# A change to a kernel

A Trainium2 kernel in raw Bass. Each change is traced through the code before it is run; then its result is given, and at the end why.

## The inputs

From the reference program:

~~~python
kernel_name = 'mk_seq_preln_d1_jaxref_r4_06a885'
_drawn_inputs = setup_inputs
def setup_inputs(seed: int=0):
    np.random.seed(seed)
    _w = jnp.asarray
    def _L0_attn_setup():
        import jax, jax.numpy as jnp
        import numpy as np
        D_MODEL = 256
        H = 4
        DK = 128
        DV = 64
        EPS = 1e-05
        SCALE = DK ** (-0.5)
        def _delta_rule(q, k, v, beta):
            b = q.shape[0]
            qt = jnp.moveaxis(q, 1, 0)
            kt = jnp.moveaxis(k, 1, 0)
            vt = jnp.moveaxis(v, 1, 0)
            bt = jnp.moveaxis(beta, 1, 0)
            S0 = jnp.zeros((b, H, DK, DV), q.dtype)
            def step(S, inp):
                q_t, k_t, v_t, b_t = inp
                pred = jnp.einsum('bhk,bhkv->bhv', k_t, S)
                delta = (v_t - pred) * b_t[..., None]
                S = S + k_t[..., :, None] * delta[..., None, :]
                o_t = jnp.einsum('bhk,bhkv->bhv', q_t, S)
                return (S, o_t)
            _, o = jax.lax.scan(step, S0, (qt, kt, vt, bt))
            return jnp.moveaxis(o, 0, 1)
        key = jax.random.key(seed)
        ks = jax.random.split(key, 8)
        w = lambda k, i, o: jax.random.normal(k, (i, o), jnp.float32) * 2.0 ** (-2.5) * (6.0 / (i + o)) ** 0.5 * 2
        return {'x': jax.random.normal(ks[0], (2, 1024, D_MODEL), jnp.float32), 'Wq': w(ks[1], D_MODEL, H * DK), 'Wk': w(ks[2], D_MODEL, H * DK), 'Wv': w(ks[3], D_MODEL, H * DV), 'Wb': w(ks[4], D_MODEL, H), 'Wg': w(ks[5], D_MODEL, H * DV), 'Wo': w(ks[6], H * DV, D_MODEL), 'norm_w': jnp.ones((DV,), jnp.float32)}
    _L0_attn_in = _L0_attn_setup()
    def _L0_ffn_setup():
        import jax, jax.numpy as jnp
        import numpy as np
        B, S, D, E, K = (4, 512, 256, 8, 2)
        H = 4 * D
        key = jax.random.key(seed)
        k0, k1, k2, k3 = jax.random.split(key, 4)
        x = jax.random.normal(k0, (B, S, D), dtype=jnp.float32)
        router_w = jax.random.normal(k1, (E, D), dtype=jnp.float32) * 0.02
        w1 = jax.random.normal(k2, (E, H, D), dtype=jnp.float32) * 0.02
        w2 = jax.random.normal(k3, (E, D, H), dtype=jnp.float32) * 0.02
        return {'x': x, 'router_w': router_w, 'w1': w1, 'w2': w2}
    _L0_ffn_in = _L0_ffn_setup()
    _d = {'L0_attn_x': _L0_attn_in['x'], 'L0_attn_Wq': _L0_attn_in['Wq'], 'L0_attn_Wk': _L0_attn_in['Wk'], 'L0_attn_Wv': _L0_attn_in['Wv'], 'L0_attn_Wb': _L0_attn_in['Wb'], 'L0_attn_Wg': _L0_attn_in['Wg'], 'L0_attn_Wo': _L0_attn_in['Wo'], 'L0_attn_norm_w': _L0_attn_in['norm_w'], 'L0_ffn_router_w': _L0_ffn_in['router_w'], 'L0_ffn_w1': _L0_ffn_in['w1'], 'L0_ffn_w2': _L0_ffn_in['w2']}
    _x0 = _d['L0_attn_x']
    _d['L0_attn_x'] = jax.random.normal(jax.random.fold_in(jax.random.key(seed), 1), (8, 512, 256), dtype=_x0.dtype)
    del _x0
    return _d
def setup_inputs(seed=0):
    import zlib
    import numpy as np
    out = dict(_drawn_inputs(seed))
    spreads = {'L0_attn_norm_w': (1.0, 0.2)}
    factors = {}
    for name, (base, spread) in spreads.items():
        noise = np.random.default_rng([zlib.crc32(name.encode()), seed]).standard_normal(out[name].shape)
        drawn = base * np.exp(spread * noise) if base else spread * noise
        out[name] = jnp.asarray(drawn.astype(out[name].dtype))
    for name, factor in factors.items():
        out[name] = (out[name] * factor).astype(out[name].dtype)
    return out
~~~

## The kernel

This version passes the check below. Parts that the changes do not touch are left out, as marked.

~~~python
import concourse.bass as bass
from concourse import mybir
from contextlib import ExitStack
P = 128
B, N, D = 8, 512, 256
H, DK, DV = 4, 128, 64
E, HID = 8, 1024
T = B * N // P
C = N // P
G = T // C
KC = D // P
KH = HID // P
# ... lines 13 to 41 left out
XR = 8
# ... lines 43 to 58 left out
def build(nc, x, wq, wk, wvg, wb, wo, norm_w, router, w1, w2, eye, fconst, iconst, out):
# ... lines 60 to 62 left out
    with ctx:
        def sb(name, shape, dt=fp32):
            return ctx.enter_context(nc.sbuf_tensor(name, shape, dt))
        def sem(name):
            return ctx.enter_context(nc.semaphore(name))
# ... lines 68 to 76 left out
        wb_s = sb("wb_s", [P, 2, KC, H], fp16)
# ... lines 78 to 112 left out
        x_s = sb("x_s", [P, XR, D])
# ... lines 114 to 123 left out
        S = sb("S", [P, 2, H, DV])
# ... lines 125 to 164 left out
        base = sb("base", [P, E])
        xnT_flat = rest[:, 0:2 * D].bitcast(fp32)
        e_units, e_cum, e_prev, e_offset, e_hop, e_count, e_count_i, e_units_i, e_rows = [xnT_flat[:, E * n:E * (n + 1)] for n in range(9)]
        e_count_i, e_units_i = e_count_i.bitcast(i32), e_units_i.bitcast(i32)
        e_passed, e_hops = [xnT_flat[:, 16 * E + n * FIRST * E:16 * E + (n + 1) * FIRST * E].rearrange("p (t e) -> p t e", e=E) for n in range(2)]
        S_flat = S[:, :, :, :].rearrange("p q h n -> p (q h n)")
        units, cum, prev, offset, hop, units_i = [S_flat[:, 2 * E * n:2 * E * (n + 1)].rearrange("p (n e) -> p n e", n=2) for n in range(6)]
        taken, count, count_i, pad_row = [S_flat[:, E * n:E * (n + 1)] for n in range(12, 16)]
        units_i, count_i, pad_row = units_i.bitcast(i32), count_i.bitcast(i32), pad_row.bitcast(i32)
        others = ENTRIES - FIRST
        tab_rows = S_flat[:, 16 * E:16 * E + others]
        gs_flat = gs[:, :, :, :].rearrange("p r h n -> p (r h n)")
        passed, hops = [gs_flat[:, n * others * E:(n + 1) * others * E].rearrange("p (t e) -> p t e", e=E) for n in range(2)]
        def row_pair(flat):
            return flat[:, 0:2 * RW].rearrange("p (a n) -> p a n", a=2)
        Lh_flat = Lh[:, :, :, :].rearrange("p r h n -> p (r h n)").bitcast(fp32)
        Vp_flat = Vp[:, :, :, :].rearrange("p r h n -> p (r h n)")
        x_flat = x_s[:, :, :].rearrange("p r n -> p (r n)")
        xg = [row_pair(x_flat), row_pair(Lh_flat), row_pair(Vp_flat), rowA[:, 2 * C:2 * C + 2, :]]
        hhi = late[:, 0:2 * KH * PE_TOK].rearrange("p (s m n) -> p s m n", s=2, m=KH)
        x_f = late[:, 2 * KH * PE_TOK:2 * half].rearrange("p (s k n) -> p s k n", s=4, k=KC)
        xTh, xTl = x_f[:, 0:2, :, :], x_f[:, 2:4, :, :]
        yrow = rest.bitcast(fp32).rearrange("p (q a n) -> p q a n", q=2, a=2)
        hf = kq_wvg[:, 0:2 * RING * 4 * H * P // 3].bitcast(fp32).rearrange("p (m n) -> p m n", m=4)
        kpat_flat = KpAT[:, :, :, :, :].rearrange("p a s h n -> p (a s h n)")
        hlo = kpat_flat[:, 0:4 * 512].bitcast(fp16).rearrange("p (s m n) -> p s m n", s=2, m=KH)
        w2_late = [wqk[:, :, :, :, :].rearrange("p a v k n -> p (a v k n)").rearrange("p (e v n) -> p e v n", v=2, n=D),
                   kq_wvg[:, 2 * 4 * H * P:].rearrange("p (e v n) -> p e v n", v=2, n=D)]
        wvg_flat = kq_wvg[:, RING * 4 * H * P:].bitcast(fp32)
        def at_slot(k):
            return kpat_flat[:, k * PIECE:(k + 1) * PIECE]
        late_in = [wst[:, :], at_slot(0), at_slot(1), wvg_flat[:, 0:PIECE], wvg_flat[:, PIECE:2 * PIECE], at_slot(2), at_slot(5), wst[:, :]]
        yidx = sb("yidx", [P, 4, 2], i32)
        gate = sb("gate", [P, 2, 2])
        gsel = sb("gsel", [P, 2, 2])
        PS = [ctx.enter_context(nc.psum_tensor(f"ps{i}", [P, 512], fp32)) for i in range(5)]
        two = ctx.enter_context(nc.psum_tensor("ps56", [P, 1024], fp32))
        PS += [two[:, 0:512], two[:, 512:1024], ctx.enter_context(nc.psum_tensor("ps7", [P, 512], fp32))]
        def heads(ap, n):
            return ap.rearrange("p (h n) -> p h n", h=n)
        p_y = [heads(PS[q][:, 0:256], H) for q in range(2)]
        p_x = [heads(PS[q][:, 0:256], H) for q in range(2)]
        p_xt = [heads(PS[q][:, 256:512], H) for q in range(2)]
        p_kv = PS[2][:, :]
        p_o = heads(PS[3][:, 0:256], H)
        p_p = heads(PS[4][:, 0:256], H)
        p_u = heads(PS[4][:, 256:512], H)
        p_q = heads(PS[5][:, :], H)
        p_kT = heads(PS[5][:, :], H)
        p_gram = [PS[5 + a][:, :].rearrange("p (h a n) -> p h a n", h=2, a=2) for a in range(2)]
        p_gram_all = two[:, :].rearrange("p (h a n) -> p h a n", h=H, a=2)
# ... lines 216 to 222 stand in the diff
        p_xn2T = PS[7][:, 0:256]
        p_lg = PS[7][:, 0:E]
        p_gT = PS[0][:, :].rearrange("p (k n) -> p k n", k=KC)
        p_h = [PS[1 + m] for m in range(4)]
        p_yo = [PS[5 + a][:, :].rearrange("p (v n) -> p v n", v=2) for a in range(2)]
        s_fc = sem("small_constants_loaded")
        s_ident = sem("identity_loaded")
        s_tri = sem("triangles_loaded")
        s_wb = sem("wb_loaded")
        s_mask = sem("level_masks_loaded")
        s_router = sem("router_loaded")
        s_normw_in = sem("norm_weight_loaded")
        s_wload = [sem(f"{n}_loaded") for n in ("wk", "wq", "wvg", "wo")]
        s_wsh = sem("attention_weight_hi")
        s_wsl = sem("attention_weight_lo")
        s_normw = sem("norm_weight_scaled")
        s_x = [sem(f"x_loaded{c}") for c in range(XR)]
        s_x1out = [sem(f"x1_stored{c}") for c in range(XR)]
        s_w = sem("w_loaded")
        s_late = [sem(f"late_w_loaded{k}") for k in range(1, LATE - 1)]
        s_whi = sem("w_hi_ready")
        s_wlo = sem("w_lo_ready")
        s_init = sem("buffers_initialised")
        s_half_y = sem("last_tile_first_half_product")
        s_half_row = sem("last_tile_first_half_rows")
        s_Yi = sem("y_identity")
        s_rs = sem("pool_rsqrt")
        s_xn = sem("xn_ready")
        s_xnTp = sem("xnT_in_psum")
        s_xnTs = sem("xnT_hi_in_sbuf")
        s_xnTl = sem("xnT_lo_in_sbuf")
        s_bps = sem("beta_in_psum")
        s_kps = sem("k_in_psum")
        s_ksq = sem("k_squared")
        s_eb = sem("exp_beta_ready")
        s_karg = sem("k_scale_argument")
        s_kscale = sem("k_scale_ready")
        s_vscale = sem("v_scale_ready")
        s_kp = sem("kprime_ready")
        s_kTp = sem("kT_in_psum")
        s_kTs = sem("kT_hi_in_sbuf")
        s_kTl = sem("kT_lo_in_sbuf")
        s_qps = sem("qT_in_psum")
        s_qs = sem("qT_hi_in_sbuf")
        s_ql = sem("qT_lo_in_sbuf")
        s_vgps = sem("v_g_in_psum")
        s_th = sem("tanh_g_ready")
        s_gs = sem("v_and_gate_ready")
        s_gram = sem("gram_in_psum")
        s_nL = sem("neg_l_ready")
        s_Lh = sem("l_hi_ready")
        s_Ll = sem("l_lo_ready")
        s_AT = sem("masked_scores_ready")
# ... lines 276 to 301 left out
        s_oTl = sem("oT_lo_in_sbuf")
        s_wops = sem("attention_out_in_psum")
        s_res = sem("attention_residual_ready")
# ... lines 305 to 310 left out
        s_xn2Ts = sem("xn2T_in_sbuf")
        s_lgps = sem("logits_in_psum")
        s_lg = sem("logits_ready")
# ... lines 314 to 345 left out
        def done(eng, s, n, per=1, k=None):
            if n >= 0:
                eng.wait_ge(s, per * min(n, T - 1) + (per if k is None else k))
# ... lines 349 to 382 left out
        def _(sp):
            def load_x(n):
                if not 0 <= n < T:
                    return
                done(sp, s_xn2, n - XR)
                if n >= XR:
                    sp.wait_ge(s_x1out[n % XR], 16 * (n // XR))
                sp.dma_start(x_s[:, n % XR, :], x[row_tile(n), :, :]).then_inc(s_x[n % XR], 16)
# ... lines 391 to 395 left out
            def store(n):
                if not 0 <= n < T:
                    return
                done(sp, s_res, n)
                r = row_tile(n)
                sp.dma_start(out[r * P:(r + 1) * P, :], x_s[:, n % XR, :]).then_inc(s_x1out[n % XR], 16)
# ... lines 402 to 407 left out
            def next_x(n):
                if n >= XR // 2:
# ... lines 410 to 475 left out
            for c in range(3):
                sp.wait_ge(s_x1out[c], 16 * (T // XR))
            done(sp, s_xn2, T - XR + 2)
# ... lines 479 to 516 left out
        def _(pool):
# ... lines 518 to 634 left out
            for c in range(XR):
                pool.wait_ge(s_x1out[c], 16 * (T // XR))
# ... lines 637 to 668 left out
        def _(act):
            def evac(dst, src, scale=1.0):
                return act.activation(dst, src, ACT.Copy, scale=scale)
            def ln1(n):
# ... lines 673 to 677 left out
                act.activation(xn[:, :], x_s[:, n % XR, :], ACT.Identity, bias=r[:, 1:2], scale=r[:, 0:1]).then_inc(s_xn, 1)
            def ln2(n):
# ... lines 680 to 688 left out
                act.activation(rowA[:, g % RG * C + n % C, 0:D], x_s[:, n % XR, :], ACT.Identity, bias=r[:, 1:2], scale=r[:, 0:1]).then_inc(s_xn2, 1)
# ... lines 690 to 705 left out
            def beta_exp(n):
                if not 0 <= n < T:
                    return
                done(act, s_karg, n - 1)
                done(act, s_bps, n)
                act.activation(eb[:, :], p_beta, ACT.Exp, scale=-1.0 / A_SCALE).then_inc(s_eb, 1)
# ... lines 712 to 735 left out
            def x_evac(n, lev):
# ... lines 737 to 743 left out
                evac(changed(n % RING, lev), PS[q][:, :].rearrange("p (w n s) -> p w n s", w=2, s=1 << lev)).then_inc(s_xup[q], 1)
# ... lines 745 to 787 left out
            def xn2T_evac(n):
# ... lines 789 to 792 left out
                evac(xn2T[:, :, :].rearrange("p k n -> p (k n)"), p_xn2T).then_inc(s_xn2Ts, 1)
            def logits_copy(n):
# ... lines 795 to 798 left out
                evac(logits[:, n % C, :], p_lg).then_inc(s_lg, 1)
# ... lines 800 to 807 left out
                else:
                    n = PIECE // D
                    dst, src = w2_s[:, at * n:(at + 1) * n, 0, :], wst[:, :].rearrange("p (m n) -> p m n", n=D)
                evac(dst, src, W_SCALE)
            def scale_piece(j):
                if not 0 <= j < EARLY:
                    return
                evac(wst[:, :], wst[:, :], W_SCALE).then_inc(s_whi, 1)
            def weight_hi(n, dst, src, scale=A_SCALE):
                act.wait_ge(s_wload[n], 16)
                evac(dst, src, scale).then_inc(s_wsh, 1)
            def route_exp(n):
                if not 0 <= n < T or n % C < C - 1:
                    return
                act.wait_ge(s_rd, n // C + 1)
                act.activation(r8[1][:, :, :], r8[0][:, :, :], ACT.Exp).then_inc(s_rexp, 1)
            def next_ln1(n):
                if n > 1:
                    ln1(n)
            def next_xnT_evac(n):
                if n > 0:
                    xnT_evac(n)
            act.dma_start(wk_in, wk.rearrange("(k p) n -> p k n", p=P)).then_inc(s_wload[0], 16)
            act.dma_start(wvg_in, wvg.rearrange("(k p) n -> p k n", p=P)).then_inc(s_wload[2], 16)
            ln1(0)
            act.wait_ge(s_wb, 16)
            evac(wb_s[:, 0, :, :], wb_in[:, :, :], A_SCALE)
            weight_hi(0, wk_s[:, 0, :, :], wk_in)
            xnT_evac(0)
            weight_hi(1, wq_s[:, 0, :, :], wq_in)
            ln1(1)
            weight_hi(2, wvg_s[:, 0, :, :], wvg_in)
            act.wait_ge(s_normw, 1)
            weight_hi(3, wo_s[:, 0, :, :], wo_in, normw_s[:, 0:1])
            for i in range(T + 1):
                scale_piece(2 * (i - 5) + 0)
                r_half(i - 4)
                next_xnT_evac(i - 2)
                tanh_g(i - 3)
                w_evac(i - 5)
                x_evac(i - 4, 4)
                ln2(i - 6)
                route_exp(i - 7)
                l_high(i - 3)
                o_square(i - 5)
                xn2T_evac(i - 6)
                next_ln1(i - 1)
                split_hi(2 * (i - 5) + 1)
                x_evac(i - 4, 5)
                scale_piece(2 * (i - 5) + 1)
                logits_copy(i - 6)
# ... lines 859 to 866 stand in the diff
                first_w_evac(i - 4)
                x_evac(i - 3, 3)
                split_hi(2 * (i - 4) + 0)
                kT_evac(i - 2)
            def late_hi(k):
                if 0 < k < LATE - 1:
                    act.wait_ge(s_late[k - 1], 16)
                else:
                    act.wait_ge(s_w, 16 * (EARLY + (1 if k == 0 else 2)))
                if k < 4:
                    done(act, s_qps, T - 1)
                    done(act, s_kps, T - 1)
                elif k < 6:
                    done(act, s_ops, T - 3)
                else:
                    act.wait_ge(s_wlo, EARLY + k - 2)
                evac(late_entries(k)[:, :, 0, :], late_in[k].rearrange("p (m n) -> p m n", n=D), W_SCALE)
                evac(late_in[k], late_in[k], W_SCALE).then_inc(s_whi, 1)
            def xT_hi(i, q):
                act.wait_ge(s_gTp, i * 4 + (q + 1))
                if not (isinstance(i, int) and i * 4 + q < 2):
                    act.wait_ge(s_hps, i * 16 + 4 * (q - 1))
                evac(xTh[:, q % 2, :, :], p_gT).then_inc(s_gTh, 1)
            def hidden(i, q, ms=range(4)):
                for m in ms:
                    act.wait_ge(s_hps, i * 16 + (4 * q + m + 1))
                    if not (isinstance(i, int) and i * 4 + q < 1):
                        act.wait_ge(s_hlo, i * 16 + (4 * (q - 1) + m + 1))
                    if m == 0 and not (isinstance(i, int) and i * 4 + q < 2):
                        act.wait_ge(s_yops, i * 4 + (q - 1))
                    n = halves(i, q) * P
                    gelu = hf[:, m, :].rearrange("p (m n) -> p m n", m=2)[:, :, 0:n]
                    act.activation(gelu, p_h[m].rearrange("p (m n) -> p m n", m=2)[:, :, 0:n], ACT.Gelu, scale=1.0 / W_SCALE).then_inc(s_gelu, 1)
                    act.wait_ge(s_gelu, i * 16 + (4 * q + m + 1))
                    evac(hhi[:, q % 2, 2 * m:2 * m + 2, 0:n], gelu, H_SCALE).then_inc(s_hhi, 1)
            r_half(T - 3)
            xnT_evac(T - 1)
            tanh_g(T - 2)
            w_evac(T - 4)
            x_evac(T - 3, 4)
            ln2(T - 5)
            l_high(T - 2)
            o_square(T - 4)
            xn2T_evac(T - 5)
            x_evac(T - 3, 5)
            logits_copy(T - 5)
# ... lines 913 to 920 stand in the diff
            first_w_evac(T - 3)
            x_evac(T - 2, 3)
            kT_evac(T - 1)
            late_hi(0)
            r_half(T - 2)
            tanh_g(T - 1)
            w_evac(T - 3)
            x_evac(T - 2, 4)
            ln2(T - 4)
            route_exp(T - 5)
            l_high(T - 1)
            o_square(T - 3)
            xn2T_evac(T - 4)
            late_hi(1)
            x_evac(T - 2, 5)
            logits_copy(T - 4)
            x_evac(T - 1, 1)
            oT_evac(T - 3)
            state_hi(T - 3)
            x_evac(T - 1, 2)
            x_evac(T - 2, 6)
            first_w_evac(T - 2)
            x_evac(T - 1, 3)
            late_hi(2)
            r_half(T - 1)
            w_evac(T - 2)
            x_evac(T - 1, 4)
            ln2(T - 3)
            o_square(T - 2)
            xn2T_evac(T - 3)
            late_hi(3)
            x_evac(T - 1, 5)
            logits_copy(T - 3)
            oT_evac(T - 2)
            x_evac(T - 1, 6)
            first_w_evac(T - 1)
            late_hi(4)
            late_hi(5)
            w_evac(T - 1)
            ln2(T - 2)
            xT_hi(0, 0)
            o_square(T - 1)
            xn2T_evac(T - 2)
            logits_copy(T - 2)
            late_hi(6)
            xT_hi(0, 1)
            oT_evac(T - 1)
            hidden(0, 0, range(0, 1))
            late_hi(7)
            hidden(0, 0, range(1, 2))
            ln2(T - 1)
# ... lines 972 to 982 left out
            hidden(0, 1)
            route_exp(T - 1)
            expert_body(0, 1)
            for i in range(1, UNIFORM):
                expert_body(i)
            with act.Fori(UNIFORM, BODIES - 1) as i:
                expert_body(i)
            expert_body(BODIES - 1)
        @block.tensor
        def _(pe):
            def mm(dst, lhsT, rhs, start=True, stop=True, **kw):
                return pe.matmul(dst, lhsT, rhs, start=start, stop=stop, **kw)
            PARTS = ((0, 0), (0, 1), (1, 0))
            def product(dst, lhs, rhs, start=True, stop=True, **kw):
                for n, (a, b) in enumerate(PARTS):
                    last = mm(dst, lhs[a], rhs[b], start and n == 0, stop and n == 2, **kw)
                return last
            def split_mm(dst, lhs, rhs, k):
                for n, (a, b) in enumerate(PARTS):
                    last = mm(dst, lhs(a, k), rhs(b, k), k == 0 and n == 0, k == KC - 1 and n == 2)
                return last
            def xnT_of(part, k):
                return xnT[:, part, k, :]
            def xnT_make(n):
                if not 0 <= n < T:
                    return
                done(pe, s_res, n - 4)
                done(pe, s_eb, n - 1)
                if not XR <= n < T - XR:
                    done(pe, s_oTl, n - 4)
                    done(pe, s_lg, n - 5)
                    done(pe, s_xn2Ts, n - 5)
                done(pe, s_xn, n)
                for k in range(KC):
                    last = pe.transpose(p_xnT[:, k * P:(k + 1) * P], xn[:, k * P:(k + 1) * P], ident)
                last.then_inc(s_xnTp, 1)
            def k_proj(n, k):
                if not 0 <= n < T:
                    return
                if k == 0:
                    done(pe, s_gs, n - 1)
                    done(pe, s_xnTs, n)
                    done(pe, s_xnTl, n)
                    if n == 0:
                        pe.wait_ge(s_wsh, 1)
                        pe.wait_ge(s_wsl, 1)
                last = split_mm(p_kv, xnT_of, lambda part, k: wk_s[:, part, k, :], k)
                if k == KC - 1:
                    last.then_inc(s_kps, 1)
            def beta_proj(n):
                if not 0 <= n < T:
# ... lines 1034 to 1045 stand in the diff
            def q_proj(n, a):
                if not 0 <= n < T:
                    return
                if a == 0:
                    done(pe, s_AT, n - 1)
                    done(pe, s_xnTs, n)
                    done(pe, s_xnTl, n)
                    if n == 0:
                        pe.wait_ge(s_wsh, 2)
                        pe.wait_ge(s_wsl, 2)
                for h in range(2 * a, 2 * a + 2):
                    for k in range(KC):
                        last = split_mm(p_q[:, h, :], lambda part, k: wq_s[:, part, k, h * DK:(h + 1) * DK], xnT_of, k)
                if a == 1:
                    last.then_inc(s_qps, 1)
            def k_transposes(n):
                if not 0 <= n < T:
                    return
                done(pe, s_qs, n)
                done(pe, s_ql, n)
                done(pe, s_kp, n)
                for h in range(H):
                    last = pe.transpose(p_kT[:, h, :], Kp[:, n % RING, h, :], ident)
                last.then_inc(s_kTp, 1)
            def vg_proj(n, k):
                if not 0 <= n < T:
                    return
                done(pe, s_kp, n)
                if n == 0:
                    pe.wait_ge(s_wsh, 3)
                    pe.wait_ge(s_wsl, 3)
                last = split_mm(p_kv, xnT_of, lambda part, k: wvg_s[:, part, k, :], k)
                if k == KC - 1:
                    last.then_inc(s_vgps, 1)
            def gram(n, a):
                if not 0 <= n < T:
                    return
# ... lines 1083 to 1088 stand in the diff
                    hh = [KQ[:, n % RING, part, 2 * a + h, :, :] for part in range(2)]
                    last = product(p_gram[a][:, h, :, :], [x[:, 0, :] for x in hh], hh)
                last.then_inc(s_gram, 1)
            def y_make(n, lev):
                if not 0 <= n < T:
                    return
                q, r = n % 2, n % RING
                if lev == 0:
                    done(pe, s_xup[q], n // 2 - 1, 6)
                    done(pe, s_Lh, n)
                    pe.wait_ge(s_Xi[r], 16 * (n // RING + 1))
                elif lev == 1:
                    done(pe, s_x0[q], n // 2)
                else:
                    done(pe, s_xup[q], n // 2, 6, lev - 1)
                for h in range(H):
                    last = mm(packed(p_y[q], lev)[:, h], Lh[:, r, h, :], even(X[:, r, :, :], lev)[:, h])
                last.then_inc(s_yps[q], 1)
            def x_make(n, lev):
                if not 0 <= n < T:
                    return
                q, r = n % 2, n % RING
                done(pe, s_ys[q], n // 2, 6, lev)
                for h in range(H):
                    if lev < LEVELS - 1:
                        mm(packed(p_x[q], lev)[:, h], XT[:, r, h, :], even(Y[:, lev - 1, :, :], lev)[:, h])
                    last = mm(packed(p_xt[q], lev)[:, h], Y[:, lev - 1, h, :], odd(XT[:, r, :, :], lev)[:, h])
                last.then_inc(s_xps[q], 1)
            def p_make(n):
                if not 0 <= n < T or chunk(n) == 0:
                    return
                reach(pe, s_s, state_updates(min(n - 2, T - 1)))
                done(pe, s_z, n - 2)
                done(pe, s_rho, n - 2)
                if not XR <= n < T - XR:
                    done(pe, s_ws, n - 2)
                pe.wait_ge(s_sl, state_updates(n - 2))
                for h in range(H):
                    last = product(p_p[:, h, :], kq(n, h, 0), parts(n, h))
                last.then_inc(s_pps, 1)
            def kq(n, h, a):
                return [KQ[:, n % RING, part, h, a, :] for part in range(2)]
            def parts(n, h):
                return [S_s[:, n % 2, part, h, :] for part in range(2)]
            def first_w(n):
                if not 0 <= n < T:
                    return
                done(pe, s_xup[n % 2], n // 2, 6)
                reach(pe, s_r, later_chunks(min(n + 1, T - 1)))
                reach(pe, s_s, state_updates(min(n - 1, T - 1)))
                done(pe, s_z, n - 1)
                if not XR <= n < T - XR:
# ... lines 1141 to 1145 left out
            def residual_make(n):
# ... lines 1147 to 1151 left out
                if not XR <= n < T - XR:
# ... lines 1153 to 1162 left out
            def corrected_w(n):
# ... lines 1164 to 1168 left out
                if not XR <= n < T - XR:
# ... lines 1170 to 1182 left out
            def state_make(n):
# ... lines 1184 to 1188 left out
                if not XR <= n < T - XR:
# ... lines 1190 to 1194 left out
            def out_chunk(n):
# ... lines 1196 to 1199 left out
                done(pe, s_AT, n)
# ... lines 1201 to 1203 left out
            def oT_make(n):
                if not 0 <= n < T:
                    return
                done(pe, s_lg, n - 1)
                done(pe, s_xn2Ts, n - 1)
                if not XR <= n < T - XR:
                    done(pe, s_xnTl, n + 3)
                    done(pe, s_res, n - 1)
                    done(pe, s_eb, n + 2)
# ... lines 1213 to 1215 left out
                last.then_inc(s_oTp, 1)
            def wo_make(n):
                if not 0 <= n < T:
                    return
                done(pe, s_eb, n + 3)
                done(pe, s_oTl, n)
                if not XR <= n < T - XR:
                    done(pe, s_lg, n - 1)
                    done(pe, s_xn2Ts, n - 1)
                    done(pe, s_xnTl, n + 3)
                done(pe, s_oTs, n)
                done(pe, s_oTl, n)
                if n == 0:
                    pe.wait_ge(s_wsh, 4)
                    pe.wait_ge(s_wsl, 4)
                for k in range(KC):
                    last = split_mm(p_wo, lambda part, k: oT[:, part, k, :], lambda part, k: wo_s[:, part, k, :], k)
                last.then_inc(s_wops, 1)
            def xn2T_make(n):
                if not 0 <= n < T:
                    return
                done(pe, s_xnTl, n + 4)
                done(pe, s_res, n)
                if not XR <= n < T - XR:
                    done(pe, s_eb, n + 3)
                    done(pe, s_oTl, n)
                    done(pe, s_lg, n - 1)
                done(pe, s_xn2, n)
                for k in range(KC):
                    last = pe.transpose(p_xn2T[:, k * P:(k + 1) * P], rowA[:, n // C % RG * C + n % C, k * P:(k + 1) * P], ident)
                last.then_inc(s_xn2Tp, 1)
            def logits_make(n):
                if not 0 <= n < T:
                    return
                done(pe, s_xn2Ts, n)
                done(pe, s_xnTl, n + 4)
                if not XR <= n < T - XR:
                    done(pe, s_res, n)
                    done(pe, s_eb, n + 3)
                    done(pe, s_oTl, n)
                done(pe, s_xn2Ts, n)
                if n == 0:
                    pe.wait_ge(s_router, 16)
                for k in range(KC):
                    last = mm(p_lg, xn2T[:, k, :], router_s[:, k, :], k == 0, k == KC - 1)
                last.then_inc(s_lgps, 1)
            class Ranked:
                n = 0
            def rank(n, ranks=p_rank, totals=p_tot):
                if not 0 <= n < T or n % C < C - 1:
# ... lines 1266 to 1271 stand in the diff
                    mm(ranks[:, c * E:], ones16[:, :], m[:, 0:(C - c) * E], False, c == C - 1)
                for c in range(C):
                    last = mm(totals, ones16[:, :], m[:, c * E:(c + 1) * E], c == 0, c == C - 1)
                last.then_inc(s_rank, 1)
                Ranked.n = n // C + 1
            pe.wait_ge(s_ident, 16)
            for i in range(T + 3):
                gram(i - 2, 0)
                gram(i - 2, 1)
                out_chunk(i - 4)
                y_make(i - 3, 5)
                k_proj(i - 1, 0)
                xn2T_make(i - 5)
                y_make(i - 2, 0)
                state_make(i - 4)
                x_make(i - 3, 5)
# ... lines 1288 to 1300 stand in the diff
                wo_make(i - 4)
                y_make(i - 2, 3)
                rank(i - 7)
                first_w(i - 3)
                out_state(i - 3)
                x_make(i - 2, 3)
                xnT_make(i)
                residual_make(i - 3)
                k_transposes(i - 1)
                y_make(i - 2, 4)
                vg_proj(i - 1, 0)
                vg_proj(i - 1, 1)
                corrected_w(i - 3)
                x_make(i - 2, 4)
            def xT_make(i, q):
                if isinstance(i, int):
                    i, q = divmod(i * 4 + q, 4)
                if isinstance(i, int) and i * 4 + q < FIRST + SPLITS:
                    pe.wait_ge(s_xg[q], 16 * (i + 1) + 16 * max(0, i - FIRST // 4 + 1))
                else:
                    pe.wait_ge(s_xg[q % 4], i * 16 + 16 * (q // 4 + 1 + SPLITS // 4))
                if not (isinstance(i, int) and i * 4 + q < 1):
                    pe.wait_ge(s_gTl, i * 4 + q)
                for a in range(halves(i, q)):
                    for k in range(KC):
                        last = pe.transpose(p_gT[:, k, a * P:(a + 1) * P], xg[q % 4][:, a, k * P:(k + 1) * P], ident)
                last.then_inc(s_gTp, 1)
            def expert_of(i, q, a=0):
                if split(i, q):
                    at = 2 * entry(i, q, a)
                    return pe.value_load(tab[0:1, at:at + 1], min_val=0, max_val=E - 1)
                return pe.value_load(tab[0:1, bass.ds(entry(i, q) * 2, 1)], min_val=0, max_val=E - 1)
            loaded = {}
            def load_experts(t):
                if t < TILES and split(0, t):
                    loaded[t] = [(expert_of(*divmod(t, 4), a), slice(a * P, (a + 1) * P)) for a in range(halves(*divmod(t, 4)))]
            def parts_of(i, q):
                if split(i, q) and i * 4 + q in loaded:
                    return loaded[i * 4 + q]
                if split(i, q):
                    return [(expert_of(i, q, a), slice(a * P, (a + 1) * P)) for a in range(halves(i, q))]
                return [(expert_of(i, q), slice(0, PE_TOK))]
            def up(i, q, ms=range(KH)):
                owners = parts_of(i, q)
                if 0 in ms:
                    pe.wait_ge(s_gTh, i * 4 + (q + 1))
                    pe.wait_ge(s_gTl, i * 4 + (q + 1))
                hi, lo = xTh[:, q % 2, :, :], xTl[:, q % 2, :, :]
                for m in ms:
                    if m % 2 == 0 and not (isinstance(i, int) and i * 4 + q < 1):
                        pe.wait_ge(s_gelu, i * 16 + (4 * (q - 1) + m // 2 + 1))
# ... lines 1352 to 1407 left out
            done(pe, s_lg, T - 1)
# ... lines 1409 to 1456 left out
        def _(dve):
# ... lines 1458 to 1467 left out
            def ln1_stats(n):
                if not 0 <= n < T:
                    return
                dve.wait_ge(s_x[n % XR], 16 * (n // XR + 1))
                link(dve.bn_stats(st6[:, :], x_s[:, n % XR, :]))
# ... lines 1473 to 1476 left out
            def xnT_low(n):
# ... lines 1478 to 1482 left out
                dve.tensor_tensor(xnT[:, 1, :, :].rearrange("p k n -> p (k n)"), p_xnT,
                                  xnT[:, 0, :, :].rearrange("p k n -> p (k n)"), ALU.subtract).then_inc(s_xnTl, 1)
            def oT_low(n):
# ... lines 1486 to 1488 left out
                dve.tensor_tensor(oT[:, 1, :, :].rearrange("p k n -> p (k n)"), p_oT,
                                  oT[:, 0, :, :].rearrange("p k n -> p (k n)"), ALU.subtract).then_inc(s_oTl, 1)
# ... lines 1491 to 1502 left out
            def k_norm(n):
                if not 0 <= n < T:
                    return
                done(dve, s_eb, n)
# ... lines 1507 to 1510 left out
            def k_prime(n):
                if not 0 <= n < T:
                    return
                done(dve, s_ops, n - RING)
                reach(dve, s_ups, state_updates(n - RING))
                done(dve, s_kscale, n)
                dve.tensor_tensor(Kp[:, n % RING, :, :], p_kv.rearrange("p (h n) -> p h n", h=H),
                                  col(kscale[:, n % 2, 0:H], DK), ALU.mult).then_inc(s_kp, 1)
# ... lines 1519 to 1536 left out
            def masked_scores(n):
# ... lines 1538 to 1541 left out
                dve.tensor_tensor(AT[:, n % RING, :, :], p_gram_all[:, :, 1, :],
                                  causal.unsqueeze(1).broadcast_to([P, H, P]), ALU.mult).then_inc(s_AT, 1)
# ... lines 1544 to 1616 left out
            def attention_residual(n):
# ... lines 1618 to 1620 left out
                s_ = n % XR
                dve.scalar_tensor_tensor(x_s[:, s_, :], p_wo, 1.0 / A_SCALE, x_s[:, s_, :], ALU.mult, ALU.add).then_inc(s_res, 1)
            def ln2_stats(n):
                if not 0 <= n < T:
                    return
                done(dve, s_res, n)
                link(dve.bn_stats(st6b[:, :], x_s[:, n % XR, :]))
# ... lines 1628 to 1650 left out
            def best_logit(n):
# ... lines 1652 to 1654 left out
                dve.wait_ge(s_lg, C * (g + 1))
# ... lines 1656 to 1778 left out
            weight_lo(0, wk_s, wk_in).then_inc(s_wsl, 1)
# ... lines 1780 to 1787 left out
            weight_lo(1, wq_s, wq_in).then_inc(s_wsl, 1)
# ... lines 1789 to 1798 left out
            weight_lo(2, wvg_s, wvg_in).then_inc(s_wsl, 1)
            dve.wait_ge(s_normw, 1)
            weight_lo(3, wo_s, wo_in, normw_s[:, 0:1]).then_inc(s_wsl, 1)
# ... lines 1802 to 1858 left out
                link(dve.scalar_tensor_tensor(offset[:, 1, :], taken, float(PE_TOK), offset[:, 1, :], ALU.mult, ALU.add))
                link(dve.tensor_tensor(hop[:, :, 0:E - 1], offset[:, :, 1:E], offset[:, :, 0:E - 1], ALU.subtract))
            def other_table():
                entries = [slice(0, PAIRS - FIRST), slice(PAIRS - FIRST, others)]
                places, place_offsets = place[:, FIRST:ENTRIES], place_rows[:, FIRST:ENTRIES]
                for n, at in enumerate(entries):
                    size = at.stop - at.start
                    step(dve.tensor_tensor(passed[:, at, :], cum[:, n, :].unsqueeze(1).broadcast_to([P, size, E]),
                                           places[:, at].unsqueeze(2).broadcast_to([P, size, E]), ALU.is_le))
                settled()
                step(dve.tensor_reduce(expert_f[:, FIRST:ENTRIES], passed[:, :, 0:E - 1], AX.X, ALU.add))
                for n, at in enumerate(entries):
                    step(dve.tensor_tensor(hops[:, at, :], passed[:, at, :], hop[:, n, :].unsqueeze(1).broadcast_to([P, at.stop - at.start, E]), ALU.mult))
                settled()
                link(dve.tensor_reduce(tab_rows, hops, AX.X, ALU.add))
                for n, at in enumerate(entries):
                    step(dve.scalar_tensor_tensor(tab_rows[:, at], tab_rows[:, at], offset[:, n, 0:1], place_offsets[:, at], ALU.add, ALU.add))
                settled()
                table = tab[:, 2 * FIRST:2 * ENTRIES].rearrange("p (t two) -> p t two", two=2)
                step(dve.tensor_copy(table[:, :, 0], expert_f[:, FIRST:ENTRIES]))
                settled()
                dve.tensor_scalar(table[:, :, 1], tab_rows, float(SPARE), None, ALU.min).then_inc(s_tab, 1)
            for i in range(T + 3):
                if i == T - 1:
                    dve.wait_ge(s_pos, FIRST_GROUPS)
                    step(dve.tensor_copy(run_first[:, :], run[:, :]))
                without_first(i - 8)
                masked_scores(i - 4)
                next_logit(i - 8)
                level_zero_t(i - 4)
                slots(i - 10)
                y_masked(i - 5, 5)
                o_scale(i - 6)
                level_zero(i - 4)
                state(i - 6)
                y_masked(i - 4, 1)
                o_norm(i - 6)
                next_marked(i - 8)
                next_stats(i)
                best_logit(i - 7)
                y_masked(i - 5, 6)
                second_exp(i - 9)
                next_ranked(i - 8)
                oT_low(i - 6)
                y_masked(i - 4, 2)
                state_low(i - 6)
                next_rank(i - 8)
                differences(i - 7)
                second_gate(i - 9)
                k_norm(i - 3)
                first_gate(i - 9)
# ... lines 1910 to 1917 stand in the diff
                positions(i - 9)
                kT_low(i - 3)
                chosen_positions(i - 9)
                best_marked(i - 7)
                second_expert(i - 8)
                best_rank(i - 7)
                expert_masks(i - 8)
                next_xnT_low(i - 2)
                v_gate(i - 3)
                first_expert(i - 7)
                slot_sums(i - 9)
                masked_l(i - 3)
                exp_sum(i - 8)
            def xT_lo(i, q):
                dve.wait_ge(s_gTh, i * 4 + (q + 1))
                dve.tensor_tensor(xTl[:, q % 2, :, :], p_gT, xTh[:, q % 2, :, :], ALU.subtract).then_inc(s_gTl, 1)
            def hidden_lo(i, q, ms=range(4)):
                for m in ms:
                    dve.wait_ge(s_hhi, i * 16 + (4 * q + m + 1))
                    two, n = slice(2 * m, 2 * m + 2), halves(i, q) * P
                    dve.scalar_tensor_tensor(hlo[:, q % 2, two, 0:n], hf[:, m, :].rearrange("p (m n) -> p m n", m=2)[:, :, 0:n], H_SCALE,
                                             hhi[:, q % 2, two, 0:n], ALU.mult, ALU.subtract).then_inc(s_hlo, 1)
            def rows_out(i, q):
                if not (isinstance(i, int) and i * 4 + q < 2):
                    dve.wait_ge(s_acc, i * 128 + 32 * (q - 1))
                w, par = xg[q], q % 2
                step(dve.tensor_copy(yidx[:, q, :], w[:, :, D + 3]))
                if split(i, q):
                    at = entry(i, q, 0)
                    step(dve.tensor_tensor(gsel[:, par, :], w[:, :, D + 2], expert_f[:, at:at + 2], ALU.is_equal))
                    settled()
                    link(dve.tensor_scalar(gsel[:, par, :], gsel[:, par, :], 1.0 / (W_SCALE * H_SCALE), None, ALU.mult))
                else:
                    step(dve.tensor_scalar(gsel[:, par, :], w[:, :, D + 2], expert_f[:, bass.ds(entry(i, q), 1)],
                                           1.0 / (W_SCALE * H_SCALE), ALU.is_equal, ALU.mult))
                    settled()
                link(dve.tensor_tensor(gsel[:, par, :], gsel[:, par, :], w[:, :, D + 1], ALU.mult))
                link(dve.scalar_tensor_tensor(gate[:, par, :], w[:, :, D], 1.0 / (W_SCALE * H_SCALE), gsel[:, par, :],
                                              ALU.mult, ALU.add))
                if isinstance(i, int) and i * 4 + q == TILES - 1:
                    for a in range(2):
                        if a == 0:
                            dve.wait_ge(s_half_y, 1)
                        else:
                            dve.wait_ge(s_yops, TILES)
                        link(dve.tensor_scalar(yrow[:, par, a, :], p_yo[a][:, 0, :], gate[:, par, a:a + 1], None, ALU.mult))
                        dve.scalar_tensor_tensor(yrow[:, par, a, :], p_yo[a][:, 1, :], gate[:, par, a:a + 1],
                                                 yrow[:, par, a, :], ALU.mult, ALU.add).then_inc(s_half_row if a == 0 else s_yrow, 1)
                    return
                dve.wait_ge(s_yops, i * 4 + (q + 1))
                for a in range(halves(i, q)):
# ... lines 1969 to 2087 left out
RANK_AFTER = 5
# ... lines 2089 to 2135 left out
~~~

## The check

Each version is built for the chip and then run in the instruction-level simulator with its race detector on. The run must end, and the outputs must be finite and agree with the reference within bounds. A version can fail by a data race, a semaphore race, a deadlock, NaN or inf, wrong values, a read of memory that it has not written, or a refusal by the build. The simulator fills memory that was never written with NaN and refuses most reads of bytes that still belong to an earlier tile.

## Change 1, to the kernel above

~~~diff
--- before.py
+++ after.py
@@ -216,7 +216,7 @@
         p_rank = PS[6][:, 0:C * E]
         p_tot = PS[6][:, C * E:C * E + E]
         p_rank_last, p_tot_last = PS[7][:, 0:C * E], PS[7][:, C * E:C * E + E]
-        p_beta = PS[7][:, 0:H]
+        p_beta = PS[6][:, 256:256 + H]
         p_xnT = PS[7][:, 0:256]
         p_oT = PS[7][:, 0:256]
         p_wo = PS[7][:, 0:256]
@@ -859,8 +859,8 @@
                 x_evac(i - 3, 1)
                 oT_evac(i - 5)
                 state_hi(i - 5)
+                beta_exp(i - 2)
                 k_square(i - 2)
-                beta_exp(i - 2)
                 q_evac(i - 2)
                 x_evac(i - 3, 2)
                 x_evac(i - 4, 6)
@@ -913,8 +913,8 @@
             x_evac(T - 2, 1)
             oT_evac(T - 4)
             state_hi(T - 4)
+            beta_exp(T - 1)
             k_square(T - 1)
-            beta_exp(T - 1)
             q_evac(T - 1)
             x_evac(T - 2, 2)
             x_evac(T - 3, 6)
@@ -1034,12 +1034,9 @@
                     return
                 done(pe, s_xnTs, n)
                 done(pe, s_xnTl, n)
-                done(pe, s_oTl, n - 3)
-                done(pe, s_lg, n - 4)
-                if not XR <= n < T - XR:
-                    done(pe, s_xn2Ts, n - 4)
-                    done(pe, s_xnTl, n)
-                    done(pe, s_res, n - 4)
+                done(pe, s_AT, n - 1)
+                if n == 0:
+                    pe.wait_ge(s_wsl, 2)
                 for k in range(KC):
                     last = split_mm(p_beta, xnT_of, lambda part, k: wb_s[:, part, k, :], k)
                 last.then_inc(s_bps, 1)
@@ -1083,6 +1080,7 @@
                 for s in (s_kTs, s_kTl, s_qs, s_ql):
                     done(pe, s, n)
                 if a == 1:
+                    done(pe, s_eb, n)
                     reach(pe, s_pos, Ranked.n)
                 done(pe, s_AT, n - 1)
                 for h in range(2):
@@ -1266,6 +1264,7 @@
                     return
                 pe.wait_ge(s_both, n // C + 1)
                 done(pe, s_AT, n + RANK_AFTER)
+                done(pe, s_eb, n + RANK_AFTER + 1)
                 m = both[:, :, :].rearrange("p c e -> p (c e)")
                 mm(ranks, before16[:, :], m, True, False)
                 for c in range(1, C):
@@ -1288,13 +1287,13 @@
                 y_make(i - 2, 1)
                 logits_make(i - 5)
                 k_proj(i - 1, 1)
+                beta_proj(i - 1)
                 x_make(i - 2, 1)
                 y_make(i - 3, 6)
                 oT_make(i - 4)
                 q_proj(i - 1, 0)
                 y_make(i - 2, 2)
                 q_proj(i - 1, 1)
-                beta_proj(i - 1)
                 x_make(i - 3, 6)
                 x_make(i - 2, 2)
                 p_make(i - 2)
@@ -1910,8 +1909,8 @@
                 r_make(i - 4)
                 q_low(i - 3)
                 y_masked(i - 4, 3)
+                k_prime(i - 3)
                 attention_residual(i - 6)
-                k_prime(i - 3)
                 ln2_stats(i - 6)
                 residual(i - 5)
                 y_masked(i - 4, 4)
~~~

### Trace

1. Hunks in order.
 - `p_beta` moves from `PS[7][:, 0:H]` to `PS[6][:, 256:256 + H]`, bank 6, columns 256 to 259.
 - In the ACT loop and its tail, `beta_exp` goes before `k_square`.
 - `beta_proj` loses the waits on `s_oTl`, `s_lg`, `s_xn2Ts` and `s_res`, plus a repeated `s_xnTl`. It gains `s_AT` for n-1 and, for tile 0, `s_wsl >= 2`.
 - `gram(n, 1)` gains `s_eb` n.
 - `rank(n)` gains `s_eb` n+6 (`RANK_AFTER = 5`).
 - On PE, `beta_proj(i - 1)` goes from after `q_proj(i - 1, 1)` to right after `k_proj(i - 1, 1)`.
 - On DVE, `k_prime(i - 3)` goes before `attention_residual(i - 6)`.

2. Tenants of bank 6: `p_gram[1]` (whole bank), `p_gram_all` (banks 5 and 6), `p_rank` (columns 0:32), `p_tot` (32:40), and much later `p_yo[1]`. Beta's columns lie inside the gram, and the Trainium skill's PSUM page makes any two engines in one bank and quadrant a collision. Every pair therefore needs an order.

3. Does beta overwrite a gram still being read? `beta_proj(n)` runs in PE trip n+1, after `gram(n-1, 1)`. It waits `done(pe, s_AT, n - 1)`. On DVE, `masked_l(n-1)` is issued in trip n+2 and `masked_scores(n-1)` in trip n+3, whose `.then_inc(s_AT, 1)` is the last gram read. The old overwriters, `gram` and `q_proj`, use that same count as their release. For tile 0, `done` with n=-1 does nothing and no gram exists. The write after the gram is ordered.

4. Does the next gram overwrite beta before it is read? `gram(n, 1)` in PE trip n+2 waits `done(pe, s_eb, n)`, and `beta_exp(n)` is the reader that increments `s_eb`. `gram(n, 0)` writes only bank 5. DVE reads of gram n follow `gram(n, 1)`, so they cannot meet `beta_exp(n)` in bank 6 either.

5. Rank against beta. `rank(3)` runs in PE trip 10, after `beta_proj(9)`. It waits `s_eb` for 3+6=9, exactly the last beta issued. For `rank(27)` in trip 34, n+6=33 is clamped to T-1=31 inside `done`; beta 31 was issued in trip 32.

6. Does beta overwrite a rank that DVE still reads? `beta_proj` has no `s_pos` wait of its own. After `rank(3)` in trip 10, trip 11 begins with `gram(9, 0)` and then `gram(9, 1)`, which performs `reach(pe, s_pos, Ranked.n)` with `Ranked.n` 1. `beta_proj(10)` stands behind it in the PE stream, so it is issued only after that wait. The last beta, tile 31 in trip 32, follows `gram(30, 1)`. The previous rank, `rank(23)` in trip 30, is released by `gram(29, 1)` in trip 31. The gap closes.

7. `has_written` bits: beta's first matmul has start true and clears bank 6. Are any accumulation groups open there? Each `product` of gram and each `rank` runs to its end before another group is issued, so none is open.

8. Removed waits. They guarded bank 7 against beta. Remaining bank 7 order in PE trip i: `xn2T_make(i-5)`, `logits_make(i-5)`, `oT_make(i-4)`, `wo_make(i-4)`, `xnT_make(i)`.
 - `xn2T_make(n)` waits `s_xnTl` n+4, the previous trip's transpose.
 - `logits_make(n)` waits `s_xn2Ts` n.
 - `oT_make(n)` waits `s_lg` n-1.
 - `wo_make(n)` waits `s_oTs` and `s_oTl` n.
 - `xnT_make(n)` waits `s_res` n-4.
 
 Each writer names its predecessor's reader, so none leaned on beta's removed waits.

9. Operands of the earlier beta. `s_xnTs` and `s_xnTl` n stay. The hi part of `wb_s` is written by ACT before `weight_hi(0, ...)`; `k_proj(0, 0)` waits `s_wsh` 1. VectorE and ScalarE queues are strict FIFO by the Trainium skill's TensorE page. The lo part's writer is not printed; the old order stood behind `q_proj(0)`, with `s_wsl` 2, and the new line restores that count. `weight_lo(1)` also uses the hi part of wq, so it cannot precede `weight_hi(1)`. `xnT` is still read later by `vg_proj(n)`, so moving beta earlier does not lengthen its life.

10. Swap on ACT. `beta_exp(n)` itself waits `s_karg` n-1 and `s_bps` n, so `eb` is not overwritten early. Might `k_norm(n)` have used `s_eb` as evidence of `k_square(n)`? Only `done(dve, s_eb, n)` is printed; the next four lines are left out. A separate `s_ksq` exists, but its waiter is not shown. This is the least visible place, and no printed line shows a fault.

11. Cycle through beta? `beta_proj(n)` needs AT(n-1), at the top of DVE trip n+3. What precedes it ends with `masked_l(n-1)`, which needs `gram(n-1)`, issued before beta on PE; `k_norm(n)`, which needs eb(n), stands after it. DVE trip n+2 needs `vg_proj(n-1)` and `wo_make(n-4)`, both from PE trip n. No cycle.

12. Cycle through rank? In PE trip i it waits eb(i-1), at ACT trip i+1. Ahead of it on ACT are `x_evac(i-2, 1)`, `oT_evac(i-4)`, `state_hi(i-4)` and `logits_copy(i-5)`. Their PE producers (`x_make(i-2, 1)`, `oT_make(i-4)`, `state_make(i-4)`, `logits_make(i-5)`) are all above `rank` in the trip. `r_half(i-3)` pairs with `p_make(i-3)` of the previous trip. `route_exp(i-6)` returns, since i-7 is 3 modulo 4 when rank acts. DVE `state(i-4)` in trip i+2 precedes `positions(i-7)`, the rank reader. No wait points past `rank`.

13. The gram wait: `q_evac(n)` follows `beta_exp(n)` on ACT, and `gram(n, 0)` already waits `s_qs` n, so the added `s_eb` wait costs no progress.

14. DVE swap. `k_prime(i-3)` waits `s_kscale` i-3, `s_ops` and the state updates for i-3-RING. It no longer has `s_res` i-6 ahead of it. On PE the nearest wait for that count is `xnT_make(i-2)`, after `wo_make(i-6)`. `k_proj(i-3)` and `beta_proj(i-3)` come earlier in that PE trip. The data are disjoint: `Kp` and `p_kv` in bank 2 against `x_s` and bank 7. The pool body is left out; on printed lines nothing closes a loop.

15. Weighing: the riskiest new access is beta's write into bank 6 beside gram and rank. It is closed by `done(pe, s_AT, n - 1)`, by `done(pe, s_eb, n)` in `gram`, by `done(pe, s_eb, n + RANK_AFTER + 1)`, and by the `s_pos` wait in the preceding `gram`. The remaining doubt is the unprinted part of `k_norm` and the pool. The forecast is that the version passes.

Verdict before the run: it passes the check (chance of passing: 84 in 100).

### Result

The version passed the check. It also gave the right result on a Trainium2 chip.

## Why change 1 passed

A near version failed with a data race:

~~~text
RaceCondition: Single-core race (core 0)
READ(wb_s) without proper synchronization with prior op WRITE(wb_s) which is DVE instruction #6, but this READ is only synchronized with DVE instructions through #5.
Prior Instruction I-21791 : DVE TensorScalarPtr wait:S[attention_weight_hi]>=1 out=[dt.float16@wb_s_set+8:[[16, 128], [1, 8]]] in=[dt.float32@wb_in_set:[[8, 128], [1, 8]], 64, dt.float16@wb_s_set:[[16, 128], [1, 8]]] op0=AluOpType.mult reverse0=False op1=AluOpType.subtract reverse1=False apply_transpose=False is_tensor_scalar_addr=False is_scalar_tensor_tensor=True is_tensor_tensor_scan=False negate_second_output=False 
[cut]
~~~

From that version to this one:

~~~diff
--- before.py
+++ after.py
@@ -1036,4 +1036,6 @@
                 done(pe, s_xnTl, n)
                 done(pe, s_AT, n - 1)
+                if n == 0:
+                    pe.wait_ge(s_wsl, 2)
                 for k in range(KC):
                     last = split_mm(p_beta, xnT_of, lambda part, k: wb_s[:, part, k, :], k)
~~~

The easiest break was tile 0's weights. `beta_proj(i - 1)` now runs right after `k_proj(i - 1, 1)`, before `q_proj(i - 1, 0)`, so it no longer inherits `pe.wait_ge(s_wsl, 2)`. `k_proj(0, 0)` supplies only `s_wsl` 1.

The near version lacked the new `if n == 0: pe.wait_ge(s_wsl, 2)`. Its message names the pair on one side: DVE instruction #6 writes the low half of `wb_s` (`wb_s_set+8`, 8 elements per partition), while the read is ordered only through #5. Likely #5 is `xnT_low(0)`, whose increment of `s_xnTl` `beta_proj(0)` waits for, and the reader is tile 0's `split_mm(p_beta, ...)`. The writing line is not printed. The second increment of `s_wsl` comes from `weight_lo(1, ...)`. That it follows #6 is inferred from the message and the pass.

The rule, from the message and the code: a semaphore count orders only the work at or before the increment that reaches it.

The new bank 6 tenancy is held separately. `done(pe, s_AT, n - 1)` keeps beta off the previous gram, `done(pe, s_eb, n)` keeps the next gram off beta, the n + 6 wait protects beta from `rank`, and gram's `s_pos` wait protects rank from the next beta. Those lines removed are not run.

The trace in hindsight. The forecast was right. Step 9 found the moved-read risk, and "the new line restores that count" is what the near version's race confirms. Steps 3 to 6 close the bank 6 pairs. Recounted: `rank(3)` in trip 10 waits for beta 9; `gram(9, 1)` precedes `beta_proj(10)` in trip 11; `rank(27)` falls in trip 34 and its wait clamps to 31.

One sentence of step 11 is not exact: what precedes `masked_scores(n-1)` on DVE does not end with `masked_l(n-1)`, since `exp_sum(i - 8)` of the same trip and `without_first(i - 8)` of the next stand between them. Those two concern tile n-6 and tile n-5, and the conclusion that there is no cycle agrees with the pass. Step 9 rested on the unprinted low-part writer and the unprinted body of `weight_lo`; step 10 on the hidden part of `k_norm`; step 14 on the unprinted pool body. The simulator pass settles those doubts for the checker. The chip run gave the right result, but it does not show each order. Step 15 ranked bank 6 as riskiest, while the near version's failure was in the weights.

To carry over. When a matmul is moved earlier on its queue, list the first-trip waits it inherited from the instructions it now precedes, and match the remaining semaphore count to the writer of each half of its weights.
